# A change to a kernel

A Trainium2 kernel in raw Bass. Each change is traced through the code before it is run; then its result is given, and at the end why.

## The reference

~~~python
import numpy as np
import jax
import jax.numpy as jnp
def _softmax(x, axis=-1):
    return jax.nn.softmax(x, axis=axis)
def _gelu(x):
    return jax.nn.gelu(x, approximate=True)
def _silu(x):
    return jax.nn.silu(x)
def _sigmoid(x):
    return jax.nn.sigmoid(x)
def _layernorm(x, axis=-1, eps=1e-05):
    m = jnp.mean(x, axis=axis, keepdims=True)
    v = jnp.var(x, axis=axis, keepdims=True)
    return (x - m) / jnp.sqrt(v + eps)
def _scatter_add(tgt, idx, src, axis=0):
    return tgt.at[idx].add(src)
def _segment_sum(src, seg, n):
    return jax.ops.segment_sum(src, seg, n)
kernel_name = 'mk_adj_preln_d2_adj_r2_e70964'
def setup_inputs(seed: int=0):
    np.random.seed(seed)
    _w = jnp.asarray
    def _rec_inputs():
        import jax
        import jax.numpy as jnp
        _gk = jax.random.key(seed)
        x = -0.0005207 + 1.001 * jax.random.normal(jax.random.fold_in(_gk, 1), (4096, 128), jnp.float32)
        _a = jax.random.bernoulli(jax.random.fold_in(_gk, 2), 0.00195312, (4096, 4096))
        _a = jnp.logical_or(_a, jnp.swapaxes(_a, -1, -2))
        _a = jnp.logical_or(_a, jnp.eye(4096, dtype=bool))
        _af = _a.astype(jnp.float32)
        _af = _af * jax.random.uniform(jax.random.fold_in(_gk, 3), (4096, 4096), jnp.float32, 0.05, 2.05)
        adj = _af
        return (x, adj)
    x, adj = _rec_inputs()
    def _L0_gnn_setup():
        import jax, jax.numpy as jnp
        import numpy as np
        N = 4096
        D = 128
        CUTOFF = 1.0
        MU = 1.0
        SIGMA = 0.5
        def sensitivity(r, mu, sigma):
            return jnp.exp(-(1.0 / r - 1.0 / mu) ** 2 / (2.0 * sigma * sigma))
        key = jax.random.key(seed)
        k_z, k_d, k_w = jax.random.split(key, 3)
        z = jax.random.normal(k_z, (N, D), dtype=jnp.float32)
        dist_matrix = jax.random.uniform(k_d, (N, N), dtype=jnp.float32) * 2.0 + 0.05
        W = jax.random.normal(k_w, (D, D), dtype=jnp.float32)
        B = jnp.zeros((D,), dtype=jnp.float32)
        return {'z': z, 'dist_matrix': dist_matrix, 'W': W, 'B': B}
    _L0_gnn_all = _L0_gnn_setup()
    _L0_gnn_in = {k: v for k, v in _L0_gnn_all.items() if k in ('W', 'B')}
    del _L0_gnn_all
    def _L1_gnn_setup():
        import jax, jax.numpy as jnp
        import numpy as np
        N = 4096
        D_IN = 128
        D_OUT = 128
        key = jax.random.key(seed)
        k1, k2, k3 = jax.random.split(key, 3)
        x = jax.random.normal(k1, (N, D_IN), dtype=jnp.float32)
        adj = jax.random.uniform(k2, (N, N), dtype=jnp.float32)
        W = jax.random.normal(k3, (D_OUT, D_IN), dtype=jnp.float32) * (1.0 / np.sqrt(D_IN))
        return {'x': x, 'adj': adj, 'W': W}
    _L1_gnn_all = _L1_gnn_setup()
    _L1_gnn_in = {k: v for k, v in _L1_gnn_all.items() if k in ('W',)}
    del _L1_gnn_all
    return {'x': x, 'adj': adj, 'L0_gnn_W': _L0_gnn_in['W'], 'L0_gnn_B': _L0_gnn_in['B'], 'L1_gnn_W': _L1_gnn_in['W']}
def reference(x, adj, L0_gnn_W, L0_gnn_B, L1_gnn_W):
    import jax
    import jax.numpy as jnp
    def _L0_gnn_ref(z, dist_matrix, W, B):
        import jax, jax.numpy as jnp
        import numpy as np
        N = 4096
        D = 128
        CUTOFF = 1.0
        MU = 1.0
        SIGMA = 0.5
        def sensitivity(r, mu, sigma):
            return jnp.exp(-(1.0 / r - 1.0 / mu) ** 2 / (2.0 * sigma * sigma))
        msg = z @ W + B
        sens = sensitivity(dist_matrix, MU, SIGMA)
        weights = jnp.where(dist_matrix < CUTOFF, sens, 0.0)
        return weights @ msg
    def _L1_gnn_ref(x, adj, W):
        import jax, jax.numpy as jnp
        import numpy as np
        N = 4096
        D_IN = 128
        D_OUT = 128
        A_hat = adj + jnp.eye(adj.shape[0], dtype=adj.dtype)
        d_inv_sqrt = jnp.sum(A_hat, axis=1) ** (-0.5)
        A_norm = d_inv_sqrt[:, None] * A_hat * d_inv_sqrt[None, :]
        support = x @ W.T
        out = A_norm @ support
        return jax.nn.relu(out)
    h = jnp.maximum(_layernorm(x, axis=-1), 0.0)
    x = x + _L0_gnn_ref(h, adj, L0_gnn_W, L0_gnn_B)
    h = jnp.maximum(_layernorm(x, axis=-1), 0.0)
    x = x + _L1_gnn_ref(h, adj, L1_gnn_W)
    return x
_drawn_inputs = setup_inputs
def setup_inputs(seed=0):
    import zlib
    import numpy as np
    out = dict(_drawn_inputs(seed))
    spreads = {'L0_gnn_B': (0.0, 0.435)}
    factors = {}
    for name, (base, spread) in spreads.items():
        noise = np.random.default_rng([zlib.crc32(name.encode()), seed]).standard_normal(out[name].shape)
        drawn = base * np.exp(spread * noise) if base else spread * noise
        out[name] = jnp.asarray(drawn.astype(out[name].dtype))
    for name, factor in factors.items():
        out[name] = (out[name] * factor).astype(out[name].dtype)
    return out
~~~

## The kernel

This version passes the check below.

~~~python
from contextlib import ExitStack
import concourse.bass as bass
from concourse import mybir
P = 128
F32 = mybir.dt.float32
ALU = mybir.AluOpType
ACT = mybir.ActivationFunctionType
AX_X = mybir.AxisListType.X
EPS = 1e-5
CUTOFF = 1.0
LN_GUARD = 2.0 ** -30
G = 8
C4 = 4
Q = 4
B = 32
T = 4
RAW, KEPT, WTS, LATE = 3, 4, 5, 3
LAG = 2
PAIRS = G * C4
UNITS = 2 * PAIRS
ORDER = [[0, 1, 2, 3, 4, 5, 6, 7]]
for turn_row in range(1, G):
    young = turn_row - 1
    ORDER.append([c for c in range(G) if c // 2 != young // 2] + [young ^ 1, young])
def col(u):
    return ORDER[u // G][u % G]
def at_once(u):
    return col(u) < u // G
def spills(u):
    return col(u) >= u // G and (u // G, col(u)) != (G - 1, G - 1)
def spill_count(u):
    return sum(spills(v) for v in range(u % KEPT, u + 1, KEPT))
def once_count(u):
    return sum(at_once(v) for v in range(u + 1))
JOBS = {15: [(0, 0)], 22: [(0, 1)], 23: [(1, 1)],
        30: [(0, 2)], 31: [(1, 2)], 33: [(2, 2)],
        38: [(0, 3)], 39: [(1, 3)], 41: [(2, 3)], 43: [(3, 3)],
        46: [(0, 4)], 47: [(1, 4)], 49: [(2, 4)], 51: [(3, 4)], 53: [(4, 4)],
        55: [(1, 5)], 57: [(2, 5)], 59: [(3, 5)], 61: [(4, 5)], 63: [(5, 5)]}
TAIL = [(2, 6), (3, 6), (4, 6), (5, 6), (6, 6), (0, 5), (0, 6), (1, 6),
        (2, 7), (3, 7), (4, 7), (5, 7), (6, 7), (7, 7), (0, 7), (1, 7)]
IN_TURN = [job for u in sorted(JOBS) for job in JOBS[u]]
LOADED = IN_TURN + [job for job in TAIL if job != (G - 1, G - 1)]
ENDS = [r for r, c in TAIL if c == G - 1]
PE_SUMS = 3
def squared_by_dve(u):
    return u < PE_SUMS * G and u % (4 if u < G else 2) == (3 if u < G else 1)
EARLY_TURNS = 5
STEPS = {"own_rows": (2, 3), "copy_x1t": (1, 2), "turn_x1": (2, 3), "make_x1": (3, 4), "copy_hid": (3, 4),
         "turn_hid": (4, 5), "multiply_support": (5, 6), "make_support": (5, 7), "sum_quads": (1, 1)}
def step_at(g, idx, name):
    return g >= 1 and idx == STEPS[name][g >= EARLY_TURNS]
def dve_squares(u):
    return sum(squared_by_dve(v) for v in range(u + 1))
def act_squares(u):
    return sum(not squared_by_dve(v) for v in range(u + 1))
def first_job(u):
    return sum(len(JOBS[v]) for v in JOBS if v < u)
def late_slot(j):
    if j < len(IN_TURN):
        return j % LATE
    tail = [(len(IN_TURN) + i) % LATE for i in range(LATE)] + [LATE + i for i in range(2 * RAW)]
    return tail[(j - len(IN_TURN)) % len(tail)]
def slot_before(j):
    return max((i for i in range(j) if late_slot(i) == late_slot(j)), default=None)
def slot_count(j):
    return sum(late_slot(i) == late_slot(j) for i in range(j + 1))
def build(nc, x, adj, w0, b0, w1, out):
    N, D = x.shape
    NT = N // P
    ROWS = N // G
    W = N // (C4 * Q)
    ctx = ExitStack()
    with ctx:
        def sb(name, shape):
            return ctx.enter_context(nc.sbuf_tensor(name, shape, F32))
        def ps(name, shape):
            return ctx.enter_context(nc.psum_tensor(name, shape, F32))
        def sem(name):
            return ctx.enter_context(nc.semaphore(name))
        spill = nc.dram_tensor("adj_t_spill", [G, G, P, T * ROWS], F32, kind="Internal").ap()
        ident = sb("ident", [P, P])
        thirty_second = sb("thirty_second", [P, 1])
        quad_sum = sb("quad_sum", [P, Q, B])
        own_quad = sb("own_quad", [P, T, Q, C4])
        ones = sb("ones", [P, B])
        w0_sb = sb("w0_sb", [D, D])
        w1t = sb("w1t", [D, D])
        b_all = sb("b_all", [P, D])
        x1 = sb("x1", [P, NT, D])
        msg = sb("msg", [P, NT, D])
        support = sb("support", [P, NT, D])
        mixed = sb("mixed", [D, 2, ROWS])
        raw = sb("raw", [P, RAW, 16, W])
        kept = sb("kept", [P, KEPT, T, ROWS])
        late = sb("late", [P, LATE, T, ROWS])
        wt = sb("wt", [P, WTS, T, ROWS])
        x1t = sb("x1t", [D, ROWS])
        hid = sb("hid", [P, T, D])
        hid_t = sb("hid_t", [D, ROWS])
        bn = sb("bn", [P, 8, 6])
        mv = sb("mv", [P, NT, 2])
        var0 = sb("var0", [P, NT])
        rs0 = sb("rs0", [P, NT])
        tmp0 = sb("tmp0", [P, 8])
        bn1 = sb("bn1", [P, T, 6])
        mv1 = sb("mv1", [P, T, 2])
        rowpart = sb("rowpart", [P, 2, T, Q, C4])
        rowown = sb("rowown", [P, T, Q, C4])
        pows = sb("pows", [P, 2, T])
        inv = sb("inv", [P, 2, T])
        tmp1 = sb("tmp1", [P, 2, T])
        scale = sb("scale", [P, T])
        dinv = sb("dinv", [P, NT])
        ones_row = late[0:1, 0, 0, 0:P]
        b_row = late[0:1, 0, 0, P:P + D]
        w1_sb = late[:, 0, 1, 0:D]
        END_SLOT = (UNITS - 4) % KEPT
        mix_end = [kept[:, END_SLOT, i, :] for i in range(2)]
        fin = [kept[:, END_SLOT, 2 + i, :].rearrange("p (a d) -> p a d", a=T) for i in range(2)]
        acc0 = ps("acc0", [D, ROWS])
        side = ps("side", [P, ROWS])
        mix = [ps(f"mix{i}", [D, ROWS]) for i in range(6)]
        once_bank = mix + mix[0:2]
        tail_bank = [acc0, side] + mix[2:] + mix[0:2]
        turn_bank = [mix[2], mix[3]]
        msg_bank = [mix[4], mix[5]]
        sum_bank = [mix[0], mix[3], mix[4]]
        x_loaded = [sem(f"x_loaded{i}") for i in range(C4)]
        w_loaded = sem("w_loaded")
        raw_loaded = [sem(f"raw_loaded{i}") for i in range(RAW)]
        spilled = [sem(f"spilled{i}") for i in range(KEPT)]
        late_loaded = [sem(f"late_loaded{i}") for i in range(LATE + 2 * RAW)]
        out_written = [sem(f"out_written{i}") for i in range(2)]
        ident_zeroed = sem("ident_zeroed")
        ident_done = sem("ident_done")
        ones_done = sem("ones_done")
        quads_done = sem("quads_done")
        small_mm = sem("small_mm")
        small_copied = sem("small_copied")
        bn_done = sem("bn_done")
        mv_done = sem("mv_done")
        var_done = sem("var_done")
        rs_ln = sem("rs_ln")
        rs_exp = sem("rs_exp")
        rs_newton = sem("rs_newton")
        h0_done = sem("h0_done")
        h0_turned = sem("h0_turned")
        h0_t_done = sem("h0_t_done")
        m_multiplied = sem("m_multiplied")
        msg_done = sem("msg_done")
        turned = sem("turned")
        summed = sem("summed")
        cut_done = sem("cut_done")
        ln_done = sem("ln_done")
        inv_done = sem("inv_done")
        square_done = sem("square_done")
        quad_done = sem("quad_done")
        tiles_summed = sem("tiles_summed")
        sums_copied = sem("sums_copied")
        wt_done = sem("wt_done")
        acc0_done = sem("acc0_done")
        once_done = sem("once_done")
        late_done = sem("late_done")
        evicted = sem("evicted")
        quads_summed = sem("quads_summed")
        rows_owned = sem("rows_owned")
        rows_summed = sem("rows_summed")
        x1t_copied = sem("x1t_copied")
        x1_turned = sem("x1_turned")
        x1_done = sem("x1_done")
        stats_done = sem("stats_done")
        moments_done = sem("moments_done")
        hid_done = sem("hid_done")
        pows_done = sem("pows_done")
        pows_ln = sem("pows_ln")
        pows_exp = sem("pows_exp")
        newton = sem("newton")
        scale_done = sem("scale_done")
        hid_turned = sem("hid_turned")
        hid_t_done = sem("hid_t_done")
        sup_multiplied = sem("sup_multiplied")
        sup_done = sem("sup_done")
        mix_copied = sem("mix_copied")
        mix_added = sem("mix_added")
        mix_turned = sem("mix_turned")
        out_summed = sem("out_summed")
        out_relu = sem("out_relu")
        out_done = sem("out_done")
        adj_parts = adj.rearrange("(R e h i) (C q w) -> R h C q i e w", e=16, h=2, i=B, C=C4, q=Q)
        x_parts = x.rearrange("(C q k h i) d -> C h q i k d", C=C4, q=Q, k=T, h=2, i=B)
        out_parts = out.rearrange("(C q k h i) d -> C h q i k d", C=C4, q=Q, k=T, h=2, i=B)
        def late_tile(slot):
            if slot < LATE:
                return late[:, slot]
            half = (slot - LATE) % 2
            return raw[:, (slot - LATE) // 2, half * 8:half * 8 + 8].rearrange("p e w -> p (e w)").rearrange(
                "p (k i) -> p k i", k=T)
        def by_tile(t):
            return t.rearrange("d (q k i) -> d k q i", q=Q, k=T)
        def in_tiles(t):
            return t.rearrange("d (k q i) -> d k q i", k=T, q=Q)
        block = ctx.enter_context(nc.Block())
        @block.sync
        def _(sp):
            def load(n):
                g = n // C4
                if n >= RAW:
                    if n - RAW >= PE_SUMS * C4:
                        sp.wait_ge(summed, n - RAW + 1 - PE_SUMS * C4)
                    sp.wait_ge(turned, 2 * (n - RAW + 1))
                for e in range(0, 16, 4):
                    for q in (0, 2, 1, 3):
                        sp.dma_start(raw[q * B:(q + 1) * B, n % RAW, e:e + 4],
                                     adj_parts[g // 2, g % 2, col(2 * n) // 2, q, :, e:e + 4]
                                     ).then_inc(raw_loaded[n % RAW], 16)
            def load_x(c):
                for h in range(2):
                    for q in range(Q):
                        sp.dma_start(x1[q * B:(q + 1) * B, c * 8 + h * T:c * 8 + h * T + T],
                                     x_parts[c, h, q]).then_inc(x_loaded[c], 16)
            def store(u):
                sp.dma_start(spill[u // G, col(u)],
                             kept[:, u % KEPT].rearrange("p k i -> p (k i)")).then_inc(spilled[u % KEPT], 16)
            sp.dma_start(w0_sb[:], w0).then_inc(w_loaded, 16)
            sp.dma_start(w1_sb, w1).then_inc(w_loaded, 16)
            sp.dma_start(b_row, b0.rearrange("(a d) -> a d", a=1)).then_inc(w_loaded, 16)
            load_x(0)
            load(0)
            load_x(1)
            load(1)
            load_x(2)
            load_x(3)
            load(2)
            for u in range(UNITS):
                if spills(u):
                    sp.wait_ge(turned, u + 1)
                    store(u)
                if u % 2 == 1 and u // 2 + RAW < PAIRS:
                    load(u // 2 + RAW)
            for i, r in enumerate(ENDS):
                sp.wait_ge(out_done, i + 1)
                for q in range(Q):
                    sp.dma_start(out_parts[r // 2, r % 2, q],
                                 fin[i % 2][q * B:(q + 1) * B]).then_inc(out_written[i % 2], 16)
            for i in range(2):
                sp.wait_ge(out_written[i], 64 * (G // 2))
        @block.gpsimd
        def _(pool):
            nc.gpsimd.memset(ident[:], 0.0).then_inc(ident_zeroed, 1)
            nc.gpsimd.memset(ones_row, 1.0)
            nc.gpsimd.memset(ones[:], 1.0)
            nc.gpsimd.memset(thirty_second[:], 1.0 / B).then_inc(ones_done, 1)
            pool.wait_ge(ident_zeroed, 1)
            nc.gpsimd.affine_select(out=ident[:], in_=ident[:], compare_op=ALU.not_equal, fill=1.0, base=0,
                                    pattern=[[-1, P]], channel_multiplier=1).then_inc(ident_done, 1)
            for c in range(1, C4):
                pool.wait_ge(mv_done, c + 1)
                for a in range(c * 8, c * 8 + 8):
                    last = nc.gpsimd.tensor_scalar(support[:, a, :], x1[:, a, :], mv[:, a, 0:1], 0.0,
                                                   ALU.subtract, ALU.max)
                last.then_inc(h0_done, 1)
            for j, (r, c) in enumerate(LOADED):
                slot = late_slot(j)
                u = r * G + ORDER[r].index(c)
                before = slot_before(j)
                if before is not None:
                    pool.wait_ge(late_done, before + 1)
                elif slot >= LATE:
                    last_pair = max(n for n in range(PAIRS) if n % RAW == (slot - LATE) // 2)
                    pool.wait_ge(summed, last_pair + 1 - PE_SUMS * C4)
                    pool.wait_ge(turned, 2 * last_pair + 2)
                pool.wait_ge(spilled[u % KEPT], 16 * spill_count(u))
                pool.dma_start(late_tile(slot).rearrange("p k i -> p (k i)"),
                               spill[r, c]).then_inc(late_loaded[slot], 16)
        @block.tensor
        def _(pe):
            def turn_h0(c):
                pe.wait_ge(h0_done, c + 1)
                if c >= 1:
                    pe.wait_ge(h0_t_done, c)
                for a in range(8):
                    last = nc.tensor.transpose(turn_bank[a // 4][:, (a % 4) * P:(a % 4 + 1) * P],
                                               support[:, c * 8 + a, :], ident[:])
                last.then_inc(h0_turned, 1)
            def multiply_msg(c):
                pe.wait_ge(h0_t_done, c + 1)
                if c >= 1:
                    pe.wait_ge(msg_done, c)
                for a in range(8):
                    src = (hid_t, x1t)[a // 4]
                    last = nc.tensor.matmul(msg_bank[a // 4][:, (a % 4) * P:(a % 4 + 1) * P],
                                            src[:, (a % 4) * P:(a % 4 + 1) * P], w0_sb[:], start=True, stop=True)
                last.then_inc(m_multiplied, 1)
            def multiply_weights(u):
                first, last = u % G == 0, u % G == G - 1
                pe.wait_ge(wt_done, u + 1)
                if u < G and u % 2 == 0:
                    pe.wait_ge(msg_done, u // 2 + 1)
                if first and u >= G:
                    pe.wait_ge(x1t_copied, u // G)
                for k in range(T):
                    mm = nc.tensor.matmul(acc0[:], msg[:, col(u) * T + k, :], wt[:, u % WTS, k, :],
                                          start=(first and k == 0), stop=(last and k == T - 1))
                mm.then_inc(acc0_done, 1)
            def mix_once(u):
                g, c = u // G, col(u)
                pe.wait_ge(turned, u + 1)
                if c == g - 1:
                    pe.wait_ge(sup_done, g)
                first = [v for v in range(g * G, g * G + G) if at_once(v)][0] == u
                if first and g >= 6:
                    pe.wait_ge(evicted, g - 5)
                for k in range(T):
                    mm = nc.tensor.matmul(once_bank[g][:], support[:, c * T + k, :], kept[:, u % KEPT, k, :],
                                          start=(first and k == 0), stop=False)
                mm.then_inc(once_done, 1)
            def mix_late(j, bank, start, stop):
                r, c = LOADED[j]
                slot = late_slot(j)
                pe.wait_ge(late_loaded[slot], 16 * slot_count(j))
                pe.wait_ge(sup_done, c + 1)
                for k in range(T):
                    mm = nc.tensor.matmul(bank[:], support[:, c * T + k, :], late_tile(slot)[:, k, :],
                                          start=(start and k == 0), stop=(stop and k == T - 1))
                mm.then_inc(late_done, 1)
            def sum_tiles(u):
                pe.wait_ge(turned, u + 1)
                bank = sum_bank[u // G]
                for k in range(T):
                    mm = nc.tensor.matmul(bank[k * B:(k + 1) * B, :], ones[:], kept[:, u % KEPT, k, :],
                                          start=(u % G == 0), stop=(u % G == G - 1))
                mm.then_inc(tiles_summed, 1)
            def turn_sums(g):
                pe.wait_ge(sums_copied, g + 1)
                for a in range(T):
                    mm = nc.tensor.matmul(side[:, a:a + 1], hid_t[:, a * P:(a + 1) * P], thirty_second[:],
                                          start=True, stop=True)
                mm.then_inc(quads_summed, 1)
            def sum_quads(g):
                pe.wait_ge(summed, C4 * (g + 1 - PE_SUMS))
                if g == PE_SUMS:
                    pe.wait_ge(quads_done, 2)
                nc.tensor.matmul(side[:, 0:T * Q * C4], quad_sum[:].rearrange("p q i -> p (q i)"),
                                 rowpart[:, g % 2].rearrange("p a q c -> p (a q c)"),
                                 start=True, stop=True).then_inc(quads_summed, 1)
            def turn_x1(g):
                pe.wait_ge(x1t_copied, g + 1)
                pe.wait_ge(rows_owned, g + 1)
                for a in range(T):
                    last = nc.tensor.transpose(side[:, a * P:(a + 1) * P], x1t[:, a * P:(a + 1) * P], ident[:])
                last.then_inc(x1_turned, 1)
            def turn_hid(g):
                pe.wait_ge(hid_done, g + 1)
                for a in range(T):
                    last = nc.tensor.transpose(side[:, a * P:(a + 1) * P], hid[:, a, :], ident[:])
                last.then_inc(hid_turned, 1)
            def multiply_support(g):
                pe.wait_ge(hid_t_done, g + 1)
                for a in range(T):
                    mm = nc.tensor.matmul(side[:, a * P:(a + 1) * P], hid_t[:, a * P:(a + 1) * P], w1t[:],
                                          start=True, stop=True)
                mm.then_inc(sup_multiplied, 1)
            pe.wait_ge(ident_done, 1)
            pe.wait_ge(ones_done, 1)
            pe.wait_ge(w_loaded, 48)
            nc.tensor.matmul(side[:, 0:D], ones_row, b_row, start=True, stop=True)
            nc.tensor.transpose(side[:, D:2 * D], w1_sb, ident[:]).then_inc(small_mm, 1)
            pe.wait_ge(small_copied, 1)
            for u in range(UNITS):
                g, idx = u // G, u % G
                if g == 0 and idx % 2 == 0:
                    turn_h0(idx // 2)
                    multiply_msg(idx // 2)
                if g > PE_SUMS and step_at(g, idx, "sum_quads"):
                    sum_quads(g - 1)
                if step_at(g, idx, "turn_hid"):
                    turn_hid(g - 1)
                if step_at(g, idx, "multiply_support"):
                    multiply_support(g - 1)
                if g < PE_SUMS:
                    sum_tiles(u)
                if at_once(u) and idx < G - 1 and not (g >= 6 and idx == 0):
                    mix_once(u)
                if 1 <= g <= PE_SUMS and step_at(g, idx, "sum_quads"):
                    turn_sums(g - 1)
                if step_at(g, idx, "turn_x1"):
                    turn_x1(g - 1)
                if u >= LAG:
                    multiply_weights(u - LAG)
                for i, (r, c) in enumerate(JOBS.get(u, [])):
                    mix_late(first_job(u) + i, mix[r], r == 0 and c == 0, (r, c) in ((0, 4), (1, 5)))
                if g >= 6 and idx == 0:
                    mix_once(u)
                if g >= 1 and idx == G - 1:
                    mix_once(u)
            def turn_out(i):
                r = ENDS[i]
                if r >= 2:
                    pe.wait_ge(mix_copied, i + 1)
                else:
                    pe.wait_ge(mix_added, i - 5)
                for a in range(T):
                    last = nc.tensor.transpose(tail_bank[r][:, a * P:(a + 1) * P], mix_end[i % 2][:, a * P:(a + 1) * P],
                                               ident[:])
                last.then_inc(mix_turned, 1)
            ended = 0
            loads = len(IN_TURN)
            for t, (r, c) in enumerate(TAIL):
                if t == 0:
                    sum_quads(G - 1)
                if t < LAG:
                    multiply_weights(UNITS - LAG + t)
                if t == 3:
                    turn_x1(G - 1)
                if t == 5:
                    turn_hid(G - 1)
                if t == 6:
                    multiply_support(G - 1)
                if (r, c) == (1, 6):
                    pe.wait_ge(sup_done, G)
                if (r, c) == (G - 1, G - 1):
                    for k in range(T):
                        mm = nc.tensor.matmul(tail_bank[r][:], support[:, c * T + k, :],
                                              kept[:, (UNITS - 2) % KEPT, k, :], start=False, stop=(k == T - 1))
                    mm.then_inc(late_done, 1)
                else:
                    mix_late(loads, tail_bank[r], (r, c) in ((0, 5), (1, 6)), c == G - 1)
                    loads += 1
                if c == G - 1:
                    ended += 1
                    if ended >= 2:
                        turn_out(ended - 2)
            turn_out(G - 1)
        @block.scalar
        def _(act):
            def log(u):
                v = wt[:, u % WTS]
                act.wait_ge(cut_done, u + 1)
                nc.scalar.activation(v, v, ACT.Ln, bias=LN_GUARD).then_inc(ln_done, 1)
            def invert(u):
                v = wt[:, u % WTS]
                act.wait_ge(ln_done, u + 1)
                nc.scalar.activation(v, v, ACT.Exp, scale=-1.0).then_inc(inv_done, 1)
            def square(u):
                v = wt[:, u % WTS]
                act.wait_ge(inv_done, u + 1)
                nc.scalar.activation(v, v, ACT.Square, bias=-1.0).then_inc(square_done, 1)
            def weigh(u):
                v = wt[:, u % WTS]
                if squared_by_dve(u):
                    act.wait_ge(quad_done, dve_squares(u))
                    nc.scalar.activation(v, v, ACT.Exp, scale=-2.0, bias=-2.0).then_inc(wt_done, 1)
                else:
                    act.wait_ge(square_done, act_squares(u))
                    nc.scalar.activation(v, v, ACT.Exp, scale=-2.0).then_inc(wt_done, 1)
            def copy_sums(g):
                act.wait_ge(tiles_summed, G * (g + 1))
                if g == 0:
                    act.wait_ge(m_multiplied, C4)
                else:
                    act.wait_ge(sup_multiplied, g)
                nc.scalar.copy(in_tiles(hid_t[:]), by_tile(sum_bank[g][:])).then_inc(sums_copied, 1)
            def std_rows(c):
                v = slice(c * 8, c * 8 + 8)
                act.wait_ge(var_done, c + 1)
                nc.scalar.activation(rs0[:, v], var0[:, v], ACT.Ln).then_inc(rs_ln, 1)
                act.wait_ge(rs_ln, c + 1)
                nc.scalar.activation(rs0[:, v], rs0[:, v], ACT.Exp, scale=-0.5).then_inc(rs_exp, 1)
            def copy_h0(c):
                act.wait_ge(h0_turned, c + 1)
                if c >= 1:
                    act.wait_ge(m_multiplied, c)
                nc.scalar.copy(hid_t[:], turn_bank[0][:])
                nc.scalar.copy(x1t[:], turn_bank[1][:]).then_inc(h0_t_done, 1)
            def copy_x1t(g):
                act.wait_ge(acc0_done, (g + 1) * G)
                nc.scalar.copy(in_tiles(x1t[:]), by_tile(acc0[:])).then_inc(x1t_copied, 1)
            def log_pows(g):
                act.wait_ge(pows_done, g + 1)
                nc.scalar.activation(inv[:], pows[:], ACT.Ln).then_inc(pows_ln, 1)
            def exp_pows(g):
                act.wait_ge(pows_ln, g + 1)
                nc.scalar.activation(inv[:], inv[:], ACT.Exp, scale=-0.5).then_inc(pows_exp, 1)
            def copy_hid(g):
                act.wait_ge(hid_turned, g + 1)
                nc.scalar.copy(hid_t[:], side[:]).then_inc(hid_t_done, 1)
            def evict(r):
                act.wait_ge(late_done, IN_TURN.index((r, r + 4)) + 1)
                nc.scalar.copy(mixed[:, r], mix[r][:]).then_inc(evicted, 1)
            nc.scalar.preload_act_table_set("natural_log_exp_and_others")
            act.wait_ge(small_mm, 1)
            nc.scalar.copy(w1t[:], side[:, D:2 * D])
            nc.scalar.copy(b_all[:], side[:, 0:D]).then_inc(small_copied, 1)
            std_rows(0)
            copy_h0(0)
            for u in range(UNITS):
                g, idx = u // G, u % G
                log(u)
                if u >= 1 and not squared_by_dve(u - 1):
                    square(u - 1)
                invert(u)
                if step_at(g, idx, "copy_x1t"):
                    copy_x1t(g - 1)
                if u >= 1:
                    weigh(u - 1)
                if g == 0 and idx in (1, 3, 5):
                    std_rows((idx + 1) // 2)
                    copy_h0((idx + 1) // 2)
                if 1 <= g <= PE_SUMS and idx == 0:
                    copy_sums(g - 1)
                if g >= 6 and idx == 0:
                    evict(g - 6)
                if step_at(g, idx, "copy_hid"):
                    log_pows(g - 1)
                    copy_hid(g - 1)
                    exp_pows(g - 1)
            square(UNITS - 1)
            weigh(UNITS - 1)
            copy_x1t(G - 1)
            log_pows(G - 1)
            copy_hid(G - 1)
            exp_pows(G - 1)
            for i, r in enumerate(ENDS):
                if r >= 2:
                    if i == 0:
                        act.wait_ge(once_done, once_count(UNITS - 1))
                    act.wait_ge(late_done, len(IN_TURN) + TAIL.index((r, G - 1)) + 1)
                    if i >= 2:
                        act.wait_ge(mix_turned, i - 1)
                    nc.scalar.copy(in_tiles(mix_end[i % 2]), by_tile(tail_bank[r][:])).then_inc(mix_copied, 1)
        @block.vector
        def _(dve):
            def turn(u):
                n, h = u // 2, col(u) % 2
                if u % 2 == 0:
                    dve.wait_ge(raw_loaded[n % RAW], 256 * (n // RAW + 1))
                if u >= KEPT:
                    v = u - KEPT
                    if spills(v):
                        dve.wait_ge(spilled[v % KEPT], 16 * spill_count(v))
                    if at_once(v):
                        dve.wait_ge(once_done, once_count(v))
                dst = kept[:, u % KEPT].rearrange("p k (e i) -> p e k i", i=B)
                src = raw[:, n % RAW].rearrange("p e (k h i) -> p e k h i", k=T, h=2)[:, :, :, h, :]
                nc.vector.transpose(dst, src).then_inc(turned, 1)
            def row_sum(n):
                g, jp = n // C4, n % C4
                if g >= PE_SUMS + 2 and jp == 0:
                    dve.wait_ge(quads_summed, g - 1)
                dst = rowpart[:, g % 2, :, :, jp].rearrange("p a q -> p q a")
                src = raw[:, n % RAW].rearrange("p (q a) w -> p q a w", q=Q)
                nc.vector.tensor_reduce(dst, src, AX_X, ALU.add).then_inc(summed, 1)
            def cut(u):
                v = kept[:, u % KEPT]
                dve.wait_ge(turned, u + 1)
                if u >= WTS:
                    dve.wait_ge(acc0_done, u - WTS + 1)
                nc.vector.scalar_tensor_tensor(out=wt[:, u % WTS], in0=v, scalar=CUTOFF, in1=v, op0=ALU.is_lt,
                                               op1=ALU.mult).then_inc(cut_done, 1)
            def quad(u):
                v = wt[:, u % WTS]
                dve.wait_ge(inv_done, u + 1)
                nc.vector.scalar_tensor_tensor(out=v, in0=v, scalar=-2.0, in1=v, op0=ALU.add,
                                               op1=ALU.mult).then_inc(quad_done, 1)
            def newton_step(y, a, tmp, done, before):
                nc.vector.tensor_tensor(tmp, y, y, ALU.mult).then_inc(done, 1)
                dve.wait_ge(done, before + 1)
                nc.vector.scalar_tensor_tensor(out=tmp, in0=tmp, scalar=-0.5, in1=a, op0=ALU.mult,
                                               op1=ALU.mult).then_inc(done, 1)
                dve.wait_ge(done, before + 2)
                nc.vector.scalar_tensor_tensor(out=y, in0=tmp, scalar=1.5, in1=y, op0=ALU.add,
                                               op1=ALU.mult).then_inc(done, 1)
            def take_moments(c):
                dve.wait_ge(x_loaded[c], 128)
                for a in range(8):
                    last = nc.vector.bn_stats(bn[:, a, :], x1[:, c * 8 + a, :])
                last.then_inc(bn_done, 1)
                dve.wait_ge(bn_done, c + 1)
                for a in range(8):
                    last = nc.vector.bn_aggr(mv[:, c * 8 + a, :], bn[:, a, :])
                last.then_inc(mv_done, 1)
                dve.wait_ge(mv_done, c + 1)
                nc.vector.tensor_scalar(var0[:, c * 8:c * 8 + 8], mv[:, c * 8:c * 8 + 8, 1], EPS, None,
                                        ALU.add).then_inc(var_done, 1)
                if c == 0:
                    for a in range(8):
                        last = nc.vector.tensor_scalar(support[:, a, :], x1[:, a, :], mv[:, a, 0:1], 0.0,
                                                       ALU.subtract, ALU.max)
                    last.then_inc(h0_done, 1)
            def invert_std(c):
                dve.wait_ge(rs_exp, c + 1)
                newton_step(rs0[:, c * 8:c * 8 + 8], var0[:, c * 8:c * 8 + 8], tmp0[:], rs_newton, 3 * c)
            def make_msg(c):
                dve.wait_ge(m_multiplied, c + 1)
                dve.wait_ge(rs_newton, 3 * c + 3)
                if c == 0:
                    dve.wait_ge(small_copied, 1)
                for a in range(8):
                    n = c * 8 + a
                    last = nc.vector.scalar_tensor_tensor(out=msg[:, n, :],
                                                          in0=msg_bank[a // 4][:, (a % 4) * P:(a % 4 + 1) * P],
                                                          scalar=rs0[:, n:n + 1], in1=b_all[:], op0=ALU.mult,
                                                          op1=ALU.add)
                last.then_inc(msg_done, 1)
            def make_quads():
                dve.wait_ge(ident_done, 1)
                quads = ident[:].rearrange("p (q i) -> p q i", q=Q)
                for q in range(Q):
                    nc.vector.tensor_reduce(quad_sum[:, q], ident[:].rearrange("p (q i) -> p i q", q=Q), AX_X, ALU.add)
                for a in range(T):
                    for c in range(C4):
                        last = nc.vector.tensor_reduce(own_quad[:, a, :, c:c + 1], quads, AX_X, ALU.add)
                last.then_inc(quads_done, 2)
            def own_rows(g):
                dve.wait_ge(quads_summed, g + 1)
                if g >= 1:
                    dve.wait_ge(newton, 3 * g)
                if g < PE_SUMS:
                    nc.vector.tensor_copy(pows[:, 0, :], side[:, 0:T]).then_inc(rows_owned, 1)
                    dve.wait_ge(rows_owned, g + 1)
                    return
                if g == PE_SUMS:
                    dve.wait_ge(quads_done, 2)
                nc.vector.tensor_tensor(rowown[:], side[:, 0:T * Q * C4].rearrange("p (a q c) -> p a q c", a=T, q=Q),
                                        own_quad[:], ALU.mult).then_inc(rows_owned, 1)
                dve.wait_ge(rows_owned, g + 1)
                nc.vector.tensor_reduce(pows[:, 0, :], rowown[:].rearrange("p a q c -> p a (q c)"), AX_X,
                                        ALU.add).then_inc(rows_summed, 1)
            def make_x1(g):
                rows = x1[:, g * T:(g + 1) * T, :]
                dve.wait_ge(x1_turned, g + 1)
                nc.vector.tensor_tensor(rows, side[:].rearrange("p (a d) -> p a d", a=T), rows,
                                        ALU.add).then_inc(x1_done, 1)
                dve.wait_ge(x1_done, g + 1)
                for a in range(T):
                    last = nc.vector.bn_stats(bn1[:, a, :], x1[:, g * T + a, :])
                last.then_inc(stats_done, 1)
                dve.wait_ge(stats_done, g + 1)
                for a in range(T):
                    last = nc.vector.bn_aggr(mv1[:, a, :], bn1[:, a, :])
                last.then_inc(moments_done, 1)
                dve.wait_ge(moments_done, g + 1)
                for a in range(T):
                    last = nc.vector.tensor_scalar(hid[:, a, :], x1[:, g * T + a, :], mv1[:, a, 0:1], 0.0,
                                                   ALU.subtract, ALU.max)
                last.then_inc(hid_done, 1)
                if g >= PE_SUMS:
                    dve.wait_ge(rows_summed, g + 1 - PE_SUMS)
                nc.vector.tensor_scalar(pows[:, 0, :], pows[:, 0, :], 1.0, None, ALU.add)
                nc.vector.tensor_scalar(pows[:, 1, :], mv1[:, :, 1], EPS, None, ALU.add).then_inc(pows_done, 1)
            def make_support(g):
                dve.wait_ge(pows_exp, g + 1)
                newton_step(inv[:], pows[:], tmp1[:], newton, g * 3)
                dve.wait_ge(newton, g * 3 + 3)
                nc.vector.tensor_copy(dinv[:, g * T:(g + 1) * T], inv[:, 0, :])
                nc.vector.tensor_tensor(scale[:], inv[:, 0, :], inv[:, 1, :], ALU.mult).then_inc(scale_done, 1)
                dve.wait_ge(scale_done, g + 1)
                dve.wait_ge(sup_multiplied, g + 1)
                for a in range(T):
                    last = nc.vector.tensor_scalar(support[:, g * T + a, :], side[:, a * P:(a + 1) * P],
                                                   scale[:, a:a + 1], None, ALU.mult)
                last.then_inc(sup_done, 1)
            take_moments(0)
            make_quads()
            for u in range(UNITS):
                g, idx = u // G, u % G
                turn(u)
                if g < PE_SUMS:
                    cut(u)
                    if u >= 1 and squared_by_dve(u - 1):
                        quad(u - 1)
                elif u >= 1 and squared_by_dve(u - 1):
                    quad(u - 1)
                if idx % 2 == 1 and g >= PE_SUMS:
                    row_sum(u // 2)
                if g == 0 and idx % 2 == 0:
                    invert_std(idx // 2)
                    if idx < 6:
                        take_moments(idx // 2 + 1)
                elif g == 0:
                    make_msg(idx // 2)
                if g >= PE_SUMS:
                    cut(u)
                if step_at(g, idx, "own_rows"):
                    own_rows(g - 1)
                if step_at(g, idx, "make_x1"):
                    make_x1(g - 1)
                if step_at(g, idx, "make_support"):
                    make_support(g - 1)
            own_rows(G - 1)
            make_x1(G - 1)
            make_support(G - 1)
            def finish(i):
                r = ENDS[i]
                rows = slice(r * T, r * T + T)
                dve.wait_ge(mix_turned, i + 1)
                if i >= 2:
                    dve.wait_ge(out_written[i % 2], 64 * (i // 2))
                nc.vector.tensor_tensor(fin[i % 2], tail_bank[r][:].rearrange("p (a d) -> p a d", a=T),
                                        support[:, rows, :], ALU.add).then_inc(out_summed, 1)
                dve.wait_ge(out_summed, i + 1)
                for a in range(T):
                    last = nc.vector.tensor_scalar(fin[i % 2][:, a, :], fin[i % 2][:, a, :],
                                                   dinv[:, r * T + a:r * T + a + 1], 0.0, ALU.mult, ALU.max)
                last.then_inc(out_relu, 1)
                dve.wait_ge(out_relu, i + 1)
                nc.vector.tensor_tensor(fin[i % 2], fin[i % 2], x1[:, rows, :], ALU.add).then_inc(out_done, 1)
            def add_mixed(i):
                r = ENDS[i]
                dve.wait_ge(late_done, len(IN_TURN) + TAIL.index((r, G - 1)) + 1)
                dve.wait_ge(mix_turned, i - 1)
                dve.wait_ge(evicted, 2)
                nc.vector.tensor_tensor(in_tiles(mix_end[i % 2]), by_tile(tail_bank[r][:]), by_tile(mixed[:, r]),
                                        ALU.add).then_inc(mix_added, 1)
            for i, r in enumerate(ENDS):
                if r < 2:
                    add_mixed(i)
                if i >= 1:
                    finish(i - 1)
            finish(G - 1)
_INS = ["x", "adj", "L0_gnn_W", "L0_gnn_B", "L1_gnn_W"]
def kernel(**inputs):
    import numpy as _np
    import concourse.bacc as _bacc
    from concourse import mybir as _mybir
    from concourse.bass_utils import run_bass_kernel_spmd as _run
    nc = _bacc.Bacc("TRN2", target_bir_lowering=False, num_devices=1)
    arrays, args = {}, []
    for name in _INS:
        a = _np.ascontiguousarray(inputs[name])
        arrays[f"in_{name}_dram"] = a
        args.append(nc.dram_tensor(f"in_{name}_dram", a.shape, _mybir.dt.from_np(a.dtype), kind="ExternalInput").ap())
    shape = inputs["x"].shape
    args.append(nc.dram_tensor("out_0_dram", shape, _mybir.dt.float32, kind="ExternalOutput").ap())
    build(nc, *args)
    r = _run(nc, [arrays], core_ids=[0])
    return r.results[0]["out_0_dram"]
~~~

## The check

Each version is built for the chip and then run in the instruction-level simulator with its race detector on. The run must end, and the outputs must be finite and agree with the reference within bounds. A version can fail by a data race, a semaphore race, a deadlock, NaN or inf, wrong values, a read of memory that it has not written, or a refusal by the build. The simulator fills memory that was never written with NaN and refuses most reads of bytes that still belong to an earlier tile.

## Change 1, to the kernel above

~~~diff
--- before.py
+++ after.py
@@ -14,7 +14,7 @@
 Q = 4
 B = 32
 T = 4
-RAW, KEPT, WTS, LATE = 3, 4, 5, 3
+RAW, KEPT, WTS, LATE = 3, 4, 6, 2
 LAG = 2
 PAIRS = G * C4
 UNITS = 2 * PAIRS
@@ -50,10 +50,28 @@
          "turn_hid": (4, 5), "multiply_support": (5, 6), "make_support": (5, 7), "sum_quads": (1, 1)}
 def step_at(g, idx, name):
     return g >= 1 and idx == STEPS[name][g >= EARLY_TURNS]
+POOL_TURNS = (1, 2, 3, 4)
+POOL_IDX = 2
+POOL_DELAY = 3
+def inverted_by_pool(u):
+    return u // G in POOL_TURNS and u % G == POOL_IDX
+def weigh_order():
+    order = []
+    for u in range(UNITS):
+        if not inverted_by_pool(u):
+            order.append(u)
+        if u + 1 >= POOL_DELAY and inverted_by_pool(u + 1 - POOL_DELAY):
+            order.append(u + 1 - POOL_DELAY)
+    return order
+WEIGHED = weigh_order()
+def act_inverts(u):
+    return sum(not inverted_by_pool(v) for v in range(u + 1))
+def pool_inverts(u):
+    return sum(inverted_by_pool(v) for v in range(u + 1))
+def square_count(u):
+    return sum(not squared_by_dve(v) for v in WEIGHED[:WEIGHED.index(u) + 1])
 def dve_squares(u):
     return sum(squared_by_dve(v) for v in range(u + 1))
-def act_squares(u):
-    return sum(not squared_by_dve(v) for v in range(u + 1))
 def first_job(u):
     return sum(len(JOBS[v]) for v in JOBS if v < u)
 def late_slot(j):
@@ -63,6 +81,11 @@
     return tail[(j - len(IN_TURN)) % len(tail)]
 def slot_before(j):
     return max((i for i in range(j) if late_slot(i) == late_slot(j)), default=None)
+def load_unit(j):
+    before = slot_before(j)
+    if before is None:
+        return G + 2 + j
+    return [u for u in sorted(JOBS) for _ in JOBS[u]][before] + 1
 def slot_count(j):
     return sum(late_slot(i) == late_slot(j) for i in range(j + 1))
 def build(nc, x, adj, w0, b0, w1, out):
@@ -99,6 +122,7 @@
         hid = sb("hid", [P, T, D])
         hid_t = sb("hid_t", [D, ROWS])
         bn = sb("bn", [P, 8, 6])
+        minus_one = sb("minus_one", [P, 1])
         mv = sb("mv", [P, NT, 2])
         var0 = sb("var0", [P, NT])
         rs0 = sb("rs0", [P, NT])
@@ -134,6 +158,7 @@
         out_written = [sem(f"out_written{i}") for i in range(2)]
         ident_zeroed = sem("ident_zeroed")
         ident_done = sem("ident_done")
+        power_set = sem("power_set")
         ones_done = sem("ones_done")
         quads_done = sem("quads_done")
         small_mm = sem("small_mm")
@@ -154,6 +179,7 @@
         cut_done = sem("cut_done")
         ln_done = sem("ln_done")
         inv_done = sem("inv_done")
+        pool_inv_done = sem("pool_inv_done")
         square_done = sem("square_done")
         quad_done = sem("quad_done")
         tiles_summed = sem("tiles_summed")
@@ -250,6 +276,7 @@
             nc.gpsimd.memset(ident[:], 0.0).then_inc(ident_zeroed, 1)
             nc.gpsimd.memset(ones_row, 1.0)
             nc.gpsimd.memset(ones[:], 1.0)
+            nc.gpsimd.memset(minus_one[:], -1.0).then_inc(power_set, 1)
             nc.gpsimd.memset(thirty_second[:], 1.0 / B).then_inc(ones_done, 1)
             pool.wait_ge(ident_zeroed, 1)
             nc.gpsimd.affine_select(out=ident[:], in_=ident[:], compare_op=ALU.not_equal, fill=1.0, base=0,
@@ -260,7 +287,14 @@
                     last = nc.gpsimd.tensor_scalar(support[:, a, :], x1[:, a, :], mv[:, a, 0:1], 0.0,
                                                    ALU.subtract, ALU.max)
                 last.then_inc(h0_done, 1)
-            for j, (r, c) in enumerate(LOADED):
+            def invert(u):
+                v = wt[:, u % WTS].rearrange("p k i -> p (k i)")
+                pool.wait_ge(power_set, 1)
+                pool.wait_ge(cut_done, u + 1)
+                nc.gpsimd.tensor_tensor(v, v, minus_one[:, 0:1].to_broadcast([P, T * ROWS]),
+                                        ALU.pow).then_inc(pool_inv_done, 1)
+            def load_late(j):
+                r, c = LOADED[j]
                 slot = late_slot(j)
                 u = r * G + ORDER[r].index(c)
                 before = slot_before(j)
@@ -273,6 +307,14 @@
                 pool.wait_ge(spilled[u % KEPT], 16 * spill_count(u))
                 pool.dma_start(late_tile(slot).rearrange("p k i -> p (k i)"),
                                spill[r, c]).then_inc(late_loaded[slot], 16)
+            for u in range(G, UNITS):
+                for j in range(len(IN_TURN)):
+                    if load_unit(j) == u:
+                        load_late(j)
+                if inverted_by_pool(u):
+                    invert(u)
+            for j in range(len(IN_TURN), len(LOADED)):
+                load_late(j)
         @block.tensor
         def _(pe):
             def turn_h0(c):
@@ -292,9 +334,10 @@
                     last = nc.tensor.matmul(msg_bank[a // 4][:, (a % 4) * P:(a % 4 + 1) * P],
                                             src[:, (a % 4) * P:(a % 4 + 1) * P], w0_sb[:], start=True, stop=True)
                 last.then_inc(m_multiplied, 1)
-            def multiply_weights(u):
-                first, last = u % G == 0, u % G == G - 1
-                pe.wait_ge(wt_done, u + 1)
+            def multiply_weights(n):
+                u = WEIGHED[n]
+                first, last = n % G == 0, n % G == G - 1
+                pe.wait_ge(wt_done, n + 1)
                 if u < G and u % 2 == 0:
                     pe.wait_ge(msg_done, u // 2 + 1)
                 if first and u >= G:
@@ -440,11 +483,14 @@
                 nc.scalar.activation(v, v, ACT.Ln, bias=LN_GUARD).then_inc(ln_done, 1)
             def invert(u):
                 v = wt[:, u % WTS]
-                act.wait_ge(ln_done, u + 1)
+                act.wait_ge(ln_done, act_inverts(u))
                 nc.scalar.activation(v, v, ACT.Exp, scale=-1.0).then_inc(inv_done, 1)
             def square(u):
                 v = wt[:, u % WTS]
-                act.wait_ge(inv_done, u + 1)
+                if inverted_by_pool(u):
+                    act.wait_ge(pool_inv_done, pool_inverts(u))
+                else:
+                    act.wait_ge(inv_done, act_inverts(u))
                 nc.scalar.activation(v, v, ACT.Square, bias=-1.0).then_inc(square_done, 1)
             def weigh(u):
                 v = wt[:, u % WTS]
@@ -452,7 +498,7 @@
                     act.wait_ge(quad_done, dve_squares(u))
                     nc.scalar.activation(v, v, ACT.Exp, scale=-2.0, bias=-2.0).then_inc(wt_done, 1)
                 else:
-                    act.wait_ge(square_done, act_squares(u))
+                    act.wait_ge(square_done, square_count(u))
                     nc.scalar.activation(v, v, ACT.Exp, scale=-2.0).then_inc(wt_done, 1)
             def copy_sums(g):
                 act.wait_ge(tiles_summed, G * (g + 1))
@@ -496,14 +542,21 @@
             copy_h0(0)
             for u in range(UNITS):
                 g, idx = u // G, u % G
-                log(u)
-                if u >= 1 and not squared_by_dve(u - 1):
+                pooled = u - POOL_DELAY if u >= POOL_DELAY and inverted_by_pool(u - POOL_DELAY) else None
+                if not inverted_by_pool(u):
+                    log(u)
+                if u >= 1 and not squared_by_dve(u - 1) and not inverted_by_pool(u - 1):
                     square(u - 1)
-                invert(u)
+                if not inverted_by_pool(u):
+                    invert(u)
+                if pooled is not None:
+                    square(pooled)
                 if step_at(g, idx, "copy_x1t"):
                     copy_x1t(g - 1)
-                if u >= 1:
+                if u >= 1 and not inverted_by_pool(u - 1):
                     weigh(u - 1)
+                if pooled is not None:
+                    weigh(pooled)
                 if g == 0 and idx in (1, 3, 5):
                     std_rows((idx + 1) // 2)
                     copy_h0((idx + 1) // 2)
@@ -537,6 +590,8 @@
                     dve.wait_ge(raw_loaded[n % RAW], 256 * (n // RAW + 1))
                 if u >= KEPT:
                     v = u - KEPT
+                    if v < PE_SUMS * G:
+                        dve.wait_ge(tiles_summed, v + 1)
                     if spills(v):
                         dve.wait_ge(spilled[v % KEPT], 16 * spill_count(v))
                     if at_once(v):
@@ -555,12 +610,12 @@
                 v = kept[:, u % KEPT]
                 dve.wait_ge(turned, u + 1)
                 if u >= WTS:
-                    dve.wait_ge(acc0_done, u - WTS + 1)
+                    dve.wait_ge(acc0_done, WEIGHED.index(u - WTS) + 1)
                 nc.vector.scalar_tensor_tensor(out=wt[:, u % WTS], in0=v, scalar=CUTOFF, in1=v, op0=ALU.is_lt,
                                                op1=ALU.mult).then_inc(cut_done, 1)
             def quad(u):
                 v = wt[:, u % WTS]
-                dve.wait_ge(inv_done, u + 1)
+                dve.wait_ge(inv_done, act_inverts(u))
                 nc.vector.scalar_tensor_tensor(out=v, in0=v, scalar=-2.0, in1=v, op0=ALU.add,
                                                op1=ALU.mult).then_inc(quad_done, 1)
             def newton_step(y, a, tmp, done, before):
~~~

### Trace

1. Hunks in order.
- `WTS` goes 5 to 6 and `LATE` 3 to 2, so `late_slot`, the `late_loaded` list and every `u % WTS` move.
- New helpers: `inverted_by_pool`, `WEIGHED`, `act_inverts`, `pool_inverts`, `square_count`, `load_unit`.
- New buffer `minus_one` [128,1]; new semaphores `power_set` and `pool_inv_done`.
- GpSimd gets a memset, `invert(u)`, and loads interleaved with it.
- TensorE takes weights in `WEIGHED` order.
- ScalarE skips Ln/Exp for pooled units and squares and weighs them three trips later.
- VectorE gains a `tiles_summed` wait in `turn`; the waits in `cut` and `quad` change.

2. Does it fit? Bytes per partition: `ident` 512, `thirty_second` 4, `quad_sum` 512, `own_quad` 256, `ones` 128, `w0_sb`+`w1t`+`b_all` 1536, `x1`+`msg`+`support` 49152, `mixed` 4096, `raw` 49152, `kept` 32768, `late` 16384, `wt` 49152, `x1t`+`hid`+`hid_t` 6144. That is 209796. The small ones (192+256+128+128+32+96+32+512+256+32+32+32+16+128) add 1872, and `minus_one` 4, giving 211672. The limit is about 212,800. Padding the tiny buffers to 32 bytes adds under 100, so about 1 KiB stays free.

3. The order. Pooled units are 10, 18, 26 and 34. At loop value 12, `order` gets 12 and then 10, so `WEIGHED[8:16]` is 8, 9, 11, 12, 10, 13, 14, 15. Idx 0 stays first and idx 7 last, so `start` and `stop` on `acc0` remain inside one group. ScalarE trip 11 skips `weigh(10)`, trip 12 weighs 11, and trip 13 weighs 12 and then 10. `wt_done` at `n + 1` therefore matches: n=12 waits for 13, which is unit 10.

4. Counts on ScalarE. For u=11, `act_inverts(11)` is 11, the number of Ln operations issued through trip 11. The squares at trip 13 are 12, then 10. `square_count` follows `WEIGHED`, so `weigh(10)` waits for the count that includes `square(10)`. Unit 10 is even, hence not `squared_by_dve`; 18 likewise, and 26 and 34 lie beyond 24. `quad(11)` waits for `inv_done` 11, which is its own Exp. `quad_done` still rises in unit order.

5. Reuse of `wt`. Unit 16 takes slot 4 after unit 10. `cut(16)` waits for `acc0_done` at `WEIGHED.index(10) + 1` = 13, which is the matmul of unit 10. `cut(17)` waits for 11, the matmul of unit 11. `cut(40)` waits for 37, index 36 being unit 34. Every user of a slot precedes its matmul, so the six slots are ordered.

6. Could the sixth slot loosen another order? Formerly `cut(u-1)` waited for matmul u-6, issued on TensorE in trip u-4 after `sum_tiles(u-4)`, and this protected `kept` from `turn(u)`. With six slots it reaches trip u-5 only. The new `if v < PE_SUMS * G: dve.wait_ge(tiles_summed, v + 1)` names that reader directly. `turn(12)` waits for 9, and the last such wait is `turn(27)` for 24, which is attained. The other `kept` readers have `spilled` and `once_done`. The cut's own read precedes the next unit's `turn` on VectorE, and the next `cut` waits for that `turn` by `turned` before the slot is rewritten.

7. The two `late` slots. In-turn jobs use j % 2. Job 2 (slot 0) waits for `late_done` 1. Tail slots are 0, 1, 2 to 7: job 20 has before=18 and waits for 19; job 22 takes slot 2, `raw[:, 0]`, with last pair 30, so `summed` 19 and `turned` 62. Job 28 returns to slot 0 and waits for 21. Job 34, slot 6, has before=26. There are eight `late_loaded` semaphores. The first load into slot 0 overwrites `w1_sb`, `b_row` and `ones_row`. GpSimd has by then waited for `mv_done` 4, and VectorE signals that after `make_msg(0)`, which waited for `small_copied`. That closes it.

8. Is every load issued? `load_unit` gives 10, 11, 16, 23, 24, 31, 32, 34, 39, and so on up to 60 for j=19. It never decreases and stays under 64, so all twenty are issued once and in order, and the tail follows.

9. Can GpSimd block in a cycle? Before `invert(34)` comes job 7, which waits for `late_done` 6, the job at TensorE trip 33. That trip needs weight n=31 only, and job 5 was loaded at unit 31. Before `invert(18)` comes job 2, waiting for job 0 at trip 15, which needs n=13 (unit 13) and hence the already issued `invert(10)`. Before `invert(26)`, job 4 waits for the job at trip 23.

ScalarE waits for the pooled result at trip 13. `invert(10)` needs `cut_done` 11 and `spilled[0]` 16, both available. TensorE trip 12 now needs `weigh(11)` from ScalarE trip 12, which needs cut 12. That cut waits for `acc0_done` 7, long past. `copy_hid(0)` at ScalarE trip 11 needs `turn_hid(0)`, at the head of TensorE trip 12 and before its weight matmul. `make_support(0)` in VectorE trip 13 comes after `cut(13)`. No cycle appears. Rows 2 to 4 repeat this with the same `STEPS` column.

10. The new instruction. `minus_one` is written by the memset that increments `power_set`, and `invert` waits for it. Both inputs are SBUF fp32, the output is in place, and each core works on its own partitions. The step-0 broadcast is a read. The Trainium skill's GPSIMD page bars PSUM, which is not touched. It does not say whether `ALU.pow` is accepted there; nothing printed refuses it.

11. The values. `cut` writes 0 where adj is not below 1, or where adj is 0, so nearly every element is 0. The Ln path had `bias=LN_GUARD`, giving about 2^30. The pooled path has no guard, and 0 to the power -1 is inf. Then `Square` with bias -1 gives inf, and `Exp` with scale -2 gives exp(-inf). The skill's ScalarE page says exp turns -Inf into 0. Every weight is thus 0 as intended, and `msg` times 0 stays finite. No inf reaches a matmul, and no inf minus inf occurs. The final output is finite and correct. The remaining question is whether the check counts an inf inside `wt`. The stated rule requires finite outputs, yet the failure list mentions inf on the way. The printed text does not settle it.

12. Weighing. Space, counts, slots and queue order all close. The riskiest new access is the in-place pow on `wt`, ordered by `cut_done` before and `pool_inv_done` after. The one open fault is the certain inf from 0^-1 in four units, harmless to the result but fatal if intermediates must be finite. The forecast leans narrowly to a pass, with E as the rival.

Verdict before the run: it passes the check (chance of passing: 57 in 100).

### Result

The version produced NaN or inf.

~~~text
NonfiniteError: wt has 261695 nonfinite elements, 99.82872009277344%
~~~

## Trying a fix

Step 11 found this fault. The message's 261695 nonfinite elements of `wt` fit one pooled slot of 128 × 2048 = 262144 elements, 99.8287 %. GpSimd's `invert` must restore the `LN_GUARD` that skipping `log` dropped, so the guard belongs before its pow.

~~~diff
--- before.py
+++ after.py
@@ -181,4 +181,5 @@
         inv_done = sem("inv_done")
         pool_inv_done = sem("pool_inv_done")
+        pool_guarded = sem("pool_guarded")
         square_done = sem("square_done")
         quad_done = sem("quad_done")
@@ -292,4 +293,6 @@
                 pool.wait_ge(power_set, 1)
                 pool.wait_ge(cut_done, u + 1)
+                nc.gpsimd.tensor_scalar(v, v, LN_GUARD, None, ALU.add).then_inc(pool_guarded, 1)
+                pool.wait_ge(pool_guarded, pool_inverts(u))
                 nc.gpsimd.tensor_tensor(v, v, minus_one[:, 0:1].to_broadcast([P, T * ROWS]),
                                         ALU.pow).then_inc(pool_inv_done, 1)
~~~

With 2^-30 added, a zero inverts to 2^30, squares to about 2^60 and ends as exp of a huge negative number, which is 0, as on the ScalarE path. `pool_guarded` rises once per pooled unit, matching `pool_inverts(u)`, and orders the add before the pow. No SBUF is added. What remains is a build refusal of the GpSimd add or a fault that the inf hid; both look unlikely. Chance of passing: 88 in 100.

The patched version passed the check.

The passing run confirms that the guard clears the nonfinite elements and that the added semaphore wait breaks nothing the check covers; the patched version was not run on a chip. The patch cures the fault: the zeros get the same guard as on the ScalarE path. It adds one Pool pass and a wait in each of the four pooled units. Pool has no other pow to mend.

## Why change 1 failed

The deciding rule is in the check: "NaN or inf" stands among the failures, and the message applies it to `wt`, an intermediate buffer, not only to the output. Before the change `bias=LN_GUARD` in `log` protected every unit, since its reciprocal came from Ln and Exp.

On a chip the harm is unclear. The ScalarE page measures exp of -Inf as 0, which would make the weights right if Pool's 0^-1 and `Square` both gave inf there. Not run.

The trace in hindsight. Step 11 found the cause and its extent, then step 12 discounted it. Step 11 said "The printed text does not settle it", yet the check lists "NaN or inf" as a failure of its own, beside the demand that the outputs be finite, and an inf stored in `wt` falls under it. Its remark that the list "mentions inf on the way" is not the printed wording, which names no place. The trace leaned on the reading that only final outputs count, although it had called the inf certain. That certainty should have outweighed the doubt and turned the forecast to a failure by NaN or inf.

Step 11 also treated the later chain as known. The result it cites is for exp alone, and the ScalarE page gives special results per function, so that result does not carry "`Square` with bias -1 gives inf". "The final output is finite and correct" was therefore stated too firmly.

The byte total of 211672, the `WEIGHED` order, the slot counts and the `load_unit` values hold on recount, and the patched version passed with all of them unchanged.

To carry over. When a guarded Ln/Exp reciprocal is replaced by a direct pow of -1, check that the new path keeps the guard and whether the masked input holds zeros. If the check counts inf on the way, a later Exp that would turn it into 0 does not excuse it.
